# A change to a kernel

A Trainium2 kernel in raw Bass. Each change is traced through the code before it is run; then its result is given, and at the end why.

## The inputs

The reference program's inputs, by name, type and shape:

~~~text
L0_attn_x: float32 [2, 1024, 512]
L0_attn_Wq: float32 [16, 32, 32]
L0_attn_Wdkv: float32 [16, 128, 32]
L0_attn_Wuk: float32 [16, 128, 32]
L0_attn_Wuv: float32 [16, 128, 32]
L0_attn_ln_g: float32 [16, 128]
L0_attn_ln_b: float32 [16, 128]
L0_attn_Wo_h: float32 [16, 32, 32]
L0_attn_Wo: float32 [512, 512]
L0_attn_bo: float32 [512]
L0_ffn_w_gate: float32 [512, 8]
L0_ffn_wi_0: float32 [8, 512, 256]
L0_ffn_wi_1: float32 [8, 512, 256]
L0_ffn_wo: float32 [8, 256, 512]
L0_c: float32 [2, 512]
L0_wmod: float32 [512, 3072]
L1_attn_Wqkv: float32 [512, 1536]
L1_attn_bqkv: float32 [1536]
L1_attn_Wo: float32 [512, 512]
L1_attn_bo: float32 [512]
L1_ffn_W1: float32 [2048, 512]
L1_ffn_W2: float32 [512, 2048]
L1_ffn_W3: float32 [2048, 512]
L1_c: float32 [2, 512]
L1_wmod: float32 [512, 3072]
~~~

## The kernel

This version passes the check below. Parts that the changes do not touch are left out, as marked.

~~~python
from contextlib import ExitStack
import concourse.bass as bass
import numpy as np
from concourse import mybir
P = 128
B, S, D = 2, 1024, 512
TOK = B * S
NT = TOK // P
KC = D // P
H, HD, LAT = 16, 32, 128
HG = P // HD
QB = S // P
QC = 512
NH = S // QC
# ... lines 15 to 23 left out
FR = mybir.dt.float32r
# ... lines 25 to 53 left out
class Modulation:
    SLOTS = 8
    def __init__(self, t, sem):
        self.cT = t.at("cT", [P, 2, KC, B], F32, 128)
        self.sT = t.at("sT", [P, 2 * KC * B], F32, 129)
        self.wide = t.at("mod_wide", [P, 2 * KC, HD], F32, 130)
        self.rows = [t.at(f"mod_rows{layer}", [P, 6, D], F32, (32, 144)[layer]) for layer in range(2)]
        self.pick = t.at("mod_pick", [P, B, P], F32, 143)
        self.masks = t.at("masks", [P, P], F32, 138)
        self.sel = t.at("mod_sel", [P, B], F32, 131)
        self.t1 = t.at("gate_abs", [P, D], F32, 139)
        self.t2 = t.at("gate_sign", [P, D], F32, 141)
        self.ring = [t.at(f"wmod_ring{i}", [P, KC, D], F32, 64 + 8 * i) for i in range(self.SLOTS)]
        self.s_w = [sem(f"mod_w{i}") for i in range(self.SLOTS)]
        self.s_const, self.s_c = sem("mod_const"), sem("mod_c")
        self.s_silu, self.s_pick, self.s_ps = (sem(n) for n in ("mod_silu", "mod_pick", "mod_ps"))
        self.s_ev, self.s_tr, self.s_chain, self.s_out = (
            [sem(f"mod_{n}{layer}") for layer in range(2)] for n in ("ev", "tr", "chain", "out"))
# ... lines 72 to 78 left out
def modulation(nc, t, m, psum, layer, prefetch=None):
    wide, sel = m.wide, m.sel
    cT, sT, t1, t2, masks, ring, s_w, rows, pick = m.cT, m.sT, m.t1, m.t2, m.masks, m.ring, m.s_w, m.rows[layer], m.pick
# ... lines 82 to 89 left out
            def _(sp):
                sp.dma_start(t.const[:, :], t.d_const[:, 0:C_NEG]).then_inc(s_const, 16)
                sp.dma_start(masks[:, :], t.d_const[:, C_NEG:C_TRI]).then_inc(s_const, 16)
                for l in range(2):
                    for b in range(B):
                        src = t.d_c[l][b, :].rearrange("(k p) -> p k", p=P)
                        sp.dma_start(cT[:, l, :, b], src, allow_slow_non_contiguous=True).then_inc(s_c, 16)
                m.load(nc, sp, t, 0)
                prefetch(sp)
                m.load(nc, sp, t, 1)
            @block.scalar
            def _(act):
                act.wait_ge(s_c, 64)
                nc.scalar.activation(sT[:, :], cT[:, :, :, :].rearrange("p l k b -> p (l k b)"),
                                     ACT.Silu).then_inc(s_silu, 1)
# ... lines 105 to 164 left out
class LatentLoads:
    def __init__(self, t, sem):
        self.W = {n: t.at("nat_" + n, [P, H * HD], F32, 144 + 2 * i) for i, n in enumerate(("dkv", "uk", "uv"))}
        self.S2 = {n: t.at("nat_" + n, [P, KC, HD], F32, 150 + i) for i, n in enumerate(("q", "o"))}
        self.lng = t.at("lngT", [P, H], F32, 152)
        self.lnb = t.at("lnbT", [P, H], F32, 153)
        self.s_w = sem("lat_w")
# ... lines 172 to 180 left out
def latent_weights(nc, t, lat, sem, psum):
    W, S2, lng, lnb, s_w = lat.W, lat.S2, lat.lng, lat.lnb, lat.s_w
# ... lines 183 to 193 left out
    with nc.Block() as block:
# ... lines 195 to 217 left out
        def _(dve):
# ... lines 219 to 236 left out
            for i, (n, m) in enumerate(pairs):
                nc.vector.tensor_tensor(blk4(mt[n][:, :]), blk4(psum[2 + i][:, :]), blk, ALU.mult)
                nc.vector.tensor_copy(bdt[m][:, :], psum[4 + i][:, :])
                part = psum[6][:, i * KC * HG:(i + 1) * KC * HG].rearrange("p (g a) -> p g a", a=HG)
# ... lines 241 to 251 left out
def layer_norm(nc, ctx, t, sem, psum, x, h, layer, half, name, loaded=None, save=None, tmp=128, prefetch=None, stats_done=False, saved=None, prepare=None):
# ... lines 253 to 259 left out
    with nc.Block() as block:
        @block.sync
        def _(sp):
            if prefetch is not None:
                prefetch()
            if save is not None:
                sp.dma_start(save, x[:, :, :]).then_inc(s_sv if saved is None else saved, 16)
                if saved is None:
                    sp.wait_ge(s_sv, 16)
# ... lines 269 to 294 left out
        def _(pe):
            for g in range(GR):
                pe.wait_ge(s_xn, g + 1)
                if g >= 2:
                    pe.wait_ge(s_ev, 4 * (g - 1))
                for k in range(KC):
                    for i in range(4):
                        mm = nc.tensor.transpose(psum[4 * (g % 2) + k][:, i * P:(i + 1) * P],
                                                 xn[g % 2][:, i, k * P:(k + 1) * P], t.ident)
                mm.then_inc(s_tr, 1)
        @block.scalar
        def _(act):
            act.wait_ge(s_var, 1)
            nc.scalar.activation(std[:, :], std[:, :], ACT.Sqrt).then_inc(s_std, 1)
            if prepare is not None:
                prepare.high(nc.scalar, 0)
            for g in range(GR):
                act.wait_ge(s_tr, g + 1)
                b = g // NH
                for k in range(KC):
                    at = k * B + b
                    dst = h[:, b, k, (g % NH) * QC:(g % NH + 1) * QC] if half == 0 else h[:, g, k, :]
                    nc.scalar.activation(dst, psum[4 * (g % 2) + k][:, :],
                                         ACT.Identity, scale=t.mod[:, layer, 2 * half + 1, at:at + 1],
                                         bias=t.mod[:, layer, 2 * half, at:at + 1]).then_inc(s_ev, 1)
def latent_keys_values(nc, ctx, t, sem, psum, h, k_all, v_all):
# ... lines 321 to 323 left out
    tmp = [t.at(f"lat_tmp{i}", [P, QC], F32, 144 + 2 * i) for i in range(2)]
    rt = t.at("lat_rt", [P, B * KC, QB, HG], F32, 148)
    s_y, s_prod, s_vt, s_rt, s_rtd, s_wide, s_turn, s_rb, s_kraw, s_mul, s_add, s_v, s_vev = (
        sem(f"lkv_{n}") for n in ("y", "prod", "vt", "rt", "rtd", "wide", "turn", "rb", "kraw", "mul", "add", "v",
# ... lines 328 to 336 left out
    with nc.Block() as block:
# ... lines 338 to 380 left out
        def _(dve):
            for n in range(N):
# ... lines 383 to 386 left out
                nc.vector.tensor_tensor(prod[n % 4][:, :], PY[n % 4][:, :], h[:, b, g, c * QC:(c + 1) * QC],
                                        ALU.mult).then_inc(s_prod, 1)
            dve.wait_ge(s_vt, N)
            nc.vector.tensor_scalar(rt[:, :, :, :].rearrange("p i q a -> p (i q a)"), VT[:, 0:N * SUB * HG], EPS,
                                    None, ALU.add).then_inc(s_rt, 1)
            dve.wait_ge(s_rtd, 1)
            nc.vector.reciprocal(rt[:, :, :, :], rt[:, :, :, :]).then_inc(s_rt, 1)
# ... lines 394 to 402 left out
            for n in range(N):
# ... lines 404 to 408 left out
                nc.vector.tensor_tensor(
# ... lines 410 to 412 left out
                    ALU.mult).then_inc(s_vev, 1)
# ... lines 414 to 417 left out
                nc.vector.tensor_tensor(tmp[n % 2][:, :], PK[n % 2][:, :], turned[n % 2][:, :],
                                        ALU.mult).then_inc(s_mul, 1)
        @block.scalar
        def _(act):
            act.wait_ge(s_rt, 1)
            nc.scalar.activation(rt[:, :, :, :], rt[:, :, :, :], ACT.Sqrt).then_inc(s_rtd, 1)
            for n in range(N):
                act.wait_ge(s_turn, n + 1)
                if n >= 2:
                    act.wait_ge(s_mul, n - 1)
                nc.scalar.activation(turned[n % 2][:, :], PT[n % 2][:, :], ACT.Copy).then_inc(s_rb, 1)
                i, c, _, g = place(n)
                act.wait_ge(s_mul, n + 1)
                nc.scalar.activation(k_all[:, i, c * QC:(c + 1) * QC], tmp[n % 2][:, :], ACT.Identity,
                                     bias=t.kb[:, g:g + 1]).then_inc(s_add, 1)
class QkvLoads:
    def __init__(self, t, sem):
        self.w = t.at("wqkv", [P, 3, KC, D], F32, 128)
        self.bias = t.at("bqkv", [P, 3 * KC], F32, 176)
        self.s_w = sem("qkv_w")
    def load(self, sp, t):
        for part in range(3):
            sp.dma_start(self.w[:, part, :, :],
                         t.d_Wqkv.rearrange("(k p) n -> p k n", p=P)[:, :, part * D:(part + 1) * D]
                         ).then_inc(self.s_w, 16)
        sp.dma_start(self.bias[:, :], t.d_bqkv.rearrange("(c p) -> p c", p=P),
                     allow_slow_non_contiguous=True).then_inc(self.s_w, 16)
def project_qkv(nc, t, ld, sem, psum, h, q_all, k_all, v_all):
    w, bias, s_w = ld.w, ld.bias, ld.s_w
# ... lines 447 to 450 left out
    s_whi, s_wlo, s_hhi, s_hlo, s_ps, s_ev, s_vb = (
# ... lines 452 to 457 left out
    def high(T):
        return here(under_q, T + 1) if T + 1 < GR else here(h_lo, 0)
    with nc.Block() as block:
        @block.tensor
        def _(pe):
            for T in range(GR):
                pe.wait_ge(s_hlo, T + 1)
                hi, lo = high(T), here(h_lo, T)
                for o in range(OUTS):
                    n = T * OUTS + o
                    if T == 0 and o in (0, 1, 2 * KC):
                        pe.wait_ge(s_wlo, (1, 2, 3)[(0, 1, 2 * KC).index(o)])
                    if n >= 8:
                        pe.wait_ge(s_ev, n - 7)
                    for k in range(KC):
                        for r, (a, z) in enumerate(((w_hi, hi), (w_hi, lo), (w_lo, hi))):
                            if o < 2 * KC:
                                part, g = parts[o]
# ... lines 476 to 483 left out
        def _(act):
            act.wait_ge(s_w, 64)
            for T in range(GR):
                if T == GR - 1:
                    act.wait_ge(s_ps, OUTS)
                elif T:
                    act.wait_ge(s_ps, (T - 1) * OUTS + 1)
                nc.scalar.activation(high(T), here(h, T), ACT.Copy).then_inc(s_hhi, 1)
                if T == 0:
                    for part in range(3):
                        nc.scalar.activation(w_hi[:, part, :, :], w[:, part, :, :], ACT.Copy).then_inc(s_whi, 1)
        @block.vector
        def _(dve):
            def low(T):
                dve.wait_ge(s_hhi, T + 1)
                nc.vector.tensor_tensor(here(h_lo, T), here(h, T), high(T).bitcast(F32),
                                        ALU.subtract).then_inc(s_hlo, 1)
            def low_weights(part):
                dve.wait_ge(s_whi, part + 1)
                nc.vector.tensor_tensor(w_lo[:, part, :, :], w[:, part, :, :], w_hi[:, part, :, :].bitcast(F32),
                                        ALU.subtract).then_inc(s_wlo, 1)
            scale = float(HD) ** -0.5
            low(0)
            for part in range(3):
                low_weights(part)
            nc.vector.tensor_copy(t.vb[:, :], bias[:, 2 * KC:3 * KC]).then_inc(s_vb, 1)
            for T in range(GR):
                b, c = divmod(T, NH)
                for o in range(OUTS):
                    n = T * OUTS + o
                    dve.wait_ge(s_ps, n + 1)
                    if o < 2 * KC:
                        part, g = parts[o]
                        nc.vector.tensor_scalar((q_all, k_all)[part][:, b * KC + g, c * QC:(c + 1) * QC],
                                                psum[n % 8][:, :], bias[:, part * KC + g:part * KC + g + 1],
                                                scale if part == 0 else 1.0, ALU.add, ALU.mult).then_inc(s_ev, 1)
                    else:
                        nc.vector.tensor_copy(v_all[:, b * KC:(b + 1) * KC, c * 4 + o - 2 * KC, :],
                                              psum[n % 8][:, :].rearrange("p (g c) -> p g c", g=KC)
                                              ).then_inc(s_ev, 1)
# ... lines 524 to 529 stand in the diff
            [(q, c, a) for q in range(4, QB) for c in range(NH) for a in range(HP)]]
N_S1 = len(S1_UNITS[0]) + len(S1_UNITS[1])
N_S2 = NSTEP * HP
# ... lines 533 to 541 left out
RING = 3
# ... lines 543 to 553 left out
def attention(nc, ctx, t, sem, psum, q_all, k_all, v_all, stack_at, name, o_lo, o_hi, ld):
    TAIL = 128
    qs = [t.at(f"{name}_qs{p}", [P, HP, S], FR, stack_at + 16 * p) for p in range(2)]
    ks = [t.at(f"{name}_ks{p}", [P, HP, S], FR, stack_at + 16 * p + 8) for p in range(2)]
    qh, ql, kh, kl = (t.at(f"{name}_{n}", [P, S], FR, TAIL + 4 * i) for i, n in enumerate(("qh", "ql", "kh", "kl")))
    ve = [t.at(f"{name}_ve{p}", [P, QB, HP, 2 * HD], F32, TAIL + 16 + 4 * p) for p in range(2)]
    pt = [t.at(f"{name}_pt{p}", [P, HP, QC], F32, TAIL + 24 + 4 * p) for p in range(PTS)]
    nm = [t.at(f"{name}_nm{p}", [P, 4, 4, HD], F32, TAIL + 40 + 2 * p) for p in range(2)]
    raw = t.at(f"{name}_raw", [P, 2, N_S1], F32, TAIL + 44)
    neg = t.at(f"{name}_negmax", [P, 2, 4, HP], F32, TAIL + 44.25)
# ... lines 564 to 577 stand in the diff
        return PS1[PLACE[n, what] % RING]
    def item_base(i, p, per):
        return i * (2 * per) + p * per
    with nc.Block() as block:
        @block.sync
        def _(sp):
            def stack(i, p):
                sp.wait_ge(s_split, i * 6 + 6)
                for r, (x, y) in enumerate(((qh, kh), (qh, kl), (ql, kh))):
                    for part, to in ((x, qs[p]), (y, ks[p])):
                        for a in range(HP):
                            src = part[64 * p + HD * a:64 * p + HD * a + HD, :].bitcast(F32)
                            sp.dma_start(to[HD * r:HD * r + HD, a, :].bitcast(F32), src).then_inc(s_st[p], 16)
            def result(i, p):
                sp.wait_ge(s_od, item_base(i, p, NH) + NH)
                for r, dst in enumerate((q_all, k_all)):
                    for a in range(HP):
                        sp.dma_start(dst[64 * p + HD * a:64 * p + HD * a + HD, i, :],
                                     res[p][64 * a + HD * r:64 * a + HD * r + HD, :]).then_inc(s_res[p], 16)
            stack(0, 0)
            stack(0, 1)
            for i in range(1, NI):
# ... lines 600 to 603 left out
            for p in range(2):
                sp.wait_ge(s_st[p], NI * 16 * DMAS)
            ld.load(sp)
            for p in range(2):
# ... lines 608 to 615 stand in the diff
                nc.gpsimd.sem_inc(s_seen, 1)
            def high(i):
                held()
                for x, hi in ((q_all, qh), (k_all, kh)):
                    nc.gpsimd.tensor_copy(hi[:, :], x[:, i, :]).then_inc(s_split, 1)
            def low(i, x, hi, lo, c):
                pool.wait_ge(s_split, i * 6 + 2)
                held()
                part = slice(c * QC, (c + 1) * QC)
                nc.gpsimd.tensor_tensor(lo[:, part], x[:, i, part], hi[:, part].bitcast(F32),
                                        ALU.subtract).then_inc(s_split, 1)
            def select(i, p, s):
                c, tb = STEPS[s]
                at = tb * P - c * QC
                pool.wait_ge(s_exp, item_base(i, p, N_S2) + HP * s + HP)
                held()
# ... lines 632 to 642 stand in the diff
                    at = 64 * p + HD * a
                    ins = nc.gpsimd.tensor_copy(ve[p][:, :, a, 0:HD], v_all[:, i, :, at:at + HD])
# ... lines 645 to 649 left out
            def body(i, first, last):
# ... lines 651 to 655 left out
                if not last:
                    for q in range(2):
                        pool.wait_ge(s_st[q], i * (16 * DMAS) + 16 * DMAS)
                    high(i + 1)
                    for c in range(2):
                        low(i + 1, q_all, qh, ql, c)
                for s in range(8, NSTEP):
                    select(i, 0, s)
# ... lines 664 to 670 stand in the diff
                    pool.wait_ge(s_pv, item_base(i, 1, NSTEP))
                    values(i + 1, 0)
# ... lines 673 to 685 stand in the diff
                j = PLACE[n, what] - RING
                if j >= 0:
# ... lines 688 to 764 left out
            for i in range(1, NI - 1):
                body(i, False, False)
            body(NI - 1, False, True)
            for s in range(NSTEP - LAG, NSTEP):
                pv(NI - 1, 1, s)
        @block.scalar
        def _(act):
            def rows(i, p, hf):
                act.wait_ge(s_mt, item_base(i, p, 2) + hf + 1)
                for a in range(HP):
                    ins = nc.scalar.activation(qs[p][3 * HD:P, a, hf * QC:(hf + 1) * QC],
                                               bank(2 * i + p, f"turn{hf}")[64 + HD * a:64 + HD * a + HD, :], ACT.Copy)
                ins.then_inc(s_row, 1)
            def store(i, p, c):
                act.wait_ge(s_pv, item_base(i, p, NSTEP) + (4, 12)[c])
# ... lines 780 to 796 stand in the diff
                        u = HP * s + a
                        act.wait_ge(s_s2, item_base(i, p, N_S2) + u + 1)
# ... lines 799 to 808 left out
            for x, hi in ((q_all, qh), (k_all, kh)):
                nc.scalar.activation(hi[:, :], x[:, 0, :], ACT.Copy).then_inc(s_split, 1)
# ... lines 811 to 814 left out
            body(0, True, False)
            for i in range(1, NI - 1):
# ... lines 817 to 826 stand in the diff
                units = S1_UNITS[0] + S1_UNITS[1]
                for u in range(u0, u1):
# ... lines 829 to 832 left out
                    if c == q // 4:
                        nc.vector.tensor_tensor_reduce(out=here, in0=here, in1=t.neg_row[:, QC - n:QC], scale=-1.0,
                                                       scalar=3e38, op0=ALU.add, op1=ALU.min,
# ... lines 836 to 839 left out
                    for hf, end in enumerate((8, 24)):
                        if u + 1 == end:
                            parts(i, p, hf)
            def parts(i, p, hf):
# ... lines 844 to 846 left out
                else:
                    m = neg[:, p, :, :]
                    both = raw[:, p, 8:24].rearrange("p (q c a) -> p q c a", c=NH, a=HP)
# ... lines 850 to 852 left out
                    dve.wait_ge(s_mt, item_base(i, p, 2) + hf - 1)
                hi, lo = nm[hf][:, :, 2:4, 0], nm[hf][:, :, 2:4, 1]
# ... lines 855 to 871 stand in the diff
                    part = slice(c * QC, (c + 1) * QC)
                    nc.vector.tensor_tensor(lo[:, part], x[:, 0, part], hi[:, part].bitcast(F32),
                                            ALU.subtract).then_inc(s_split, 1)
# ... lines 875 to 877 left out
            maxima(0, 0, 0, N_AHEAD)
            def body(i, last):
# ... lines 880 to 904 stand in the diff
        self.bo = t.at(f"{name}_bo", [P, D], F32, 144)
        self.s_w, self.s_b, self.s_whi, self.s_wlo, *self.s_x = t.s_proj[layer]
        self.x, self.x_src, self.d_Wo, self.d_bo = x, x_src, d_Wo, d_bo
    def load(self, sp):
        sp.dma_start(self.wo[:, :, :], self.d_Wo.rearrange("(k p) n -> p k n", p=P)).then_inc(self.s_w, 16)
# ... lines 910 to 927 stand in the diff
                                     "add"))
    with nc.Block() as block:
# ... lines 930 to 935 stand in the diff
                late_load(sp)
                sp.wait_ge(s_ps, NT)
                late.load(sp, late.LATE)
        @block.tensor
# ... lines 940 to 950 stand in the diff
                    pe.wait_ge(s_vbb, 2)
                    for k in range(KC):
                        for r, (v, w) in enumerate(((vbb_hi, wo_hi), (vbb_hi, wo_lo), (vbb_lo, wo_hi))):
                            mm = nc.tensor.matmul(psum[4][:, :], v[:, k, :], w[:, k, :],
                                                  start=(k == 0 and r == 0), stop=(k == KC - 1 and r == 2))
                    mm.then_inc(s_bp, 1)
        @block.vector
        def _(dve):
            wide = t.vb[:, :].unsqueeze(2).broadcast_to([P, KC, P])
            nc.vector.tensor_copy(vbb_hi[:, :, :], wide).then_inc(s_vbb, 1)
            dve.wait_ge(s_vbb, 1)
            nc.vector.tensor_tensor(vbb_lo[:, :, :], wide, vbb_hi[:, :, :].bitcast(F32), ALU.subtract).then_inc(s_vbb, 1)
            dve.wait_ge(s_bp, 1)
            dve.wait_ge(s_b, 16)
# ... lines 965 to 974 stand in the diff
                if n >= 3:
                    dve.wait_ge(s_add, n - 2)
                    nc.vector.bn_stats(t.stats[:, n - 3, :], x[:, n - 3, :]).then_inc(s_stats, 1)
# ... lines 978 to 986 stand in the diff
                nc.gpsimd.tensor_tensor(x[:, n, :], x[:, n, :], tmp[n % TMPS][:, :], ALU.add).then_inc(s_add, 1)
class SparseExperts:
# ... lines 989 to 994 left out
    def __init__(self, t, sem, d_wgate, d_wi, d_wo, d_rows, d_outs):
        self.d_wgate, self.d_wi, self.d_wo, self.d_rows, self.d_outs = d_wgate, d_wi, d_wo, d_rows, d_outs
        self.raw = [t.at(f"moe_wi{e}", [P, KC * 2 * M], F32, 64 + 8 * e) for e in range(E)]
        self.lo = t.at("moe_wi_lo", [P, E, KC * 2 * M], FR, 64)
        self.hi = t.at("moe_wi_hi", [P, E, KC * 2 * M], FR, 0)
        self.wg = t.at("rt_wg", [P, KC, HD], F32, self.ROUTE + 12.25)
        self.const = t.at("rt_const", [P, C_END - C_TRI], F32, self.ROUTE + 12.75)
        self.s_saved, self.s_early, self.s_whi, self.s_wlo = (
            sem(f"moe_{n}") for n in ("saved", "early", "whi", "wlo"))
        self.s_wi = [sem(f"moe_wi{i}") for i in range(E)]
        self.d_const = t.d_const
# ... lines 1006 to 1008 left out
    def high(self, act, group):
        for e in self.GROUPS[group]:
            act.wait_ge(self.s_wi[e], 16)
            if e in self.EARLY:
                act.wait_ge(self.s_saved, 16)
            act.activation(self.hi[:, e, :], self.raw[e][:, :], ACT.Copy).then_inc(self.s_whi, 1)
    def low(self, dve, group):
        for e in self.GROUPS[group]:
            dve.wait_ge(self.s_whi, self.ORDER.index(e) + 1)
            dve.tensor_tensor(self.lo[:, e, :], self.raw[e][:, :], self.hi[:, e, :].bitcast(F32),
                              ALU.subtract).then_inc(self.s_wlo, 1)
# ... lines 1020 to 1022 left out
def sparse_experts(nc, t, sem, psum, moe, h, x, d_res):
    W, R = moe.WORK, moe.ROUTE
# ... lines 1025 to 1052 left out
    RING = 4
# ... lines 1054 to 1063 left out
    wo_hi = [t.at(f"moe_wohi{i}", [P, 2, D], FR, W + 32 + 8 * i) for i in range(3)]
# ... lines 1065 to 1074 left out
    (s_xt, s_xhi, s_xlo, s_up, s_act, s_hid, s_ht, s_hhi, s_hlo, s_ohi, s_olo, s_down, s_out) = (
        sem(f"moe_{n}") for n in ("xt", "xhi", "xlo", "up", "act", "hid", "ht", "hhi", "hlo", "ohi", "olo", "down",
                                  "out"))
    s_back, s_sum, s_new, s_add, s_stats = (sem(f"moe_{n}") for n in ("back", "sum", "new", "add", "stats"))
# ... lines 1079 to 1081 left out
    with nc.Block() as block:
        @block.sync
        def _(sp):
# ... lines 1085 to 1099 left out
            for g in range(NT // 4):
                sp.dma_start(x[:, 4 * g:4 * g + 4, :], d_res[:, 4 * g:4 * g + 4, :]).then_inc(s_back, 16)
# ... lines 1102 to 1109 left out
        def _(pe):
# ... lines 1111 to 1146 left out
            def turn(j):
                pe.wait_ge(s_in[j % RING], 16 * (j // RING + 1))
# ... lines 1149 to 1173 left out
            def down(j):
                pe.wait_ge(s_hlo, j + 1)
                pe.wait_ge(s_olo, j + 1)
# ... lines 1177 to 1184 left out
            pe.wait_ge(moe.s_wlo, E)
# ... lines 1186 to 1376 left out
        def _(pool):
            pool.wait_ge(s_table, 1)
            for s in range(2):
                part = slice(s * NT, (s + 1) * NT)
# ... lines 1381 to 1399 left out
class FeedForwardBuffers:
    BLK = 2 * P
    NB = F // BLK
    def __init__(self, t, sem, name, kib):
        self.raw = [t.at(f"{name}_w{i}", [P, 3, KC * self.BLK], F32, kib + 24 * i) for i in range(2)]
        self.lo = [t.at(f"{name}_wlo{i}", [P, 3, KC * self.BLK], FR, kib + 24 * i) for i in range(2)]
        self.hi = [t.at(f"{name}_whi{i}", [P, 3, KC * self.BLK], FR, kib + 24 * i + 12) for i in range(2)]
        self.s_w = [sem(f"{name}_w{i}") for i in range(2)]
# ... lines 1408 to 1412 left out
def feed_forward(nc, ctx, t, sem, psum, h, h_lo, h_hi, x, bufs, sources, layer, name, at0, d_gates=None):
# ... lines 1414 to 1418 left out
    tmp = t.at(f"{name}_tmp", [P, 4, D], F32, at0 + 12)
# ... lines 1420 to 1441 left out
    with nc.Block() as block:
# ... lines 1443 to 1460 left out
        def _(pe):
# ... lines 1462 to 1478 left out
            def down(i, g, c):
                jj, T = divmod(g, GR)
                pe.wait_ge(s_lo, chunk(i, g, c) + 1)
                if T == 0 and c == 0:
                    pe.wait_ge(s_wlo, (i * 2 + jj) * 3 + 3)
# ... lines 1484 to 1504 left out
        def _(act):
            def weights(i, jj, which):
                if which == 0:
                    act.wait_ge(bufs.s_w[jj], i * 48 + 48)
                nc.scalar.activation(bufs.hi[jj][:, which, :], bufs.raw[jj][:, which, :],
                                     ACT.Copy).then_inc(s_whi, 1)
# ... lines 1511 to 1515 left out
            def high(i, g, c):
                act.wait_ge(s_prod if gated else s_mul, chunk(i, g, c) + 1)
                nc.scalar.activation(hid_hi[c][:, :], hid[c][:, :], ACT.Copy).then_inc(s_hi, 1)
# ... lines 1519 to 1528 left out
            for T in range(GR):
                if T == 1:
                    weights(0, 0, 2)
                nc.scalar.activation(h_hi[:, T, :, :], h[:, T, :, :], ACT.Copy).then_inc(s_hh, 1)
            loop(nc.scalar, body)
        @block.vector
        def _(dve):
            def weights(i, jj, which):
                dve.wait_ge(s_whi, (i * 2 + jj) * 3 + which + 1)
                nc.vector.tensor_tensor(bufs.lo[jj][:, which, :], bufs.raw[jj][:, which, :], bufs.hi[jj][:, which, :].bitcast(F32),
                                        ALU.subtract).then_inc(s_wlo, 1)
            def product(i, g, c):
# ... lines 1541 to 1545 left out
                nc.vector.tensor_tensor(here, act_t[c][:, :], UP1[c][:, :], ALU.mult).then_inc(s_mul, 1)
                if gated:
# ... lines 1548 to 1551 left out
                    nc.vector.tensor_tensor(here, here, gb[T][:, :], ALU.mult).then_inc(s_prod, 1)
            def residual(i, g, final=False):
                T = g % GR
                dve.wait_ge(s_down, chunk(i, g, 1) + 1)
                for sub in range(SUB):
# ... lines 1557 to 1559 left out
                    nc.vector.tensor_tensor(tmp[:, sub, :], ACC[sub][:, :], t.gate[:, layer, 1, T // NH, :],
                                            ALU.mult).then_inc(s_tmp, 1)
                for sub in range(SUB):
# ... lines 1563 to 1565 left out
                    nc.vector.tensor_tensor(here, here, tmp[:, sub, :], ALU.add).then_inc(s_xa, 1)
# ... lines 1567 to 1583 left out
            for T in range(GR):
# ... lines 1585 to 1587 left out
                nc.vector.tensor_tensor(h_lo[:, T, :, :], h[:, T, :, :], h_hi[:, T, :, :].bitcast(F32),
                                        ALU.subtract).then_inc(s_h_split, 1)
# ... lines 1590 to 1592 left out
        def _(pool):
            def body(i, first, last):
                for g in range(PER):
                    for c in range(2):
                        pool.wait_ge(s_hi, chunk(i, g, c) + 1)
                        nc.gpsimd.sem_inc(s_seen, 1)
                        nc.gpsimd.tensor_tensor(hid_lo[c][:, :], hid[c][:, :],
                                                hid_hi[c][:, :].bitcast(F32), ALU.subtract).then_inc(s_lo, 1)
            loop(nc.gpsimd, body)
def ffn_weights(nc, ctx, t, sem, psum, wd, nat, s_nat, spare, store):
# ... lines 1603 to 1607 left out
    with nc.Block() as block:
        @block.sync
        def _(sp):
            for m in range(NBL):
                j = order[2 * m] // 2
                sp.wait_ge(s_hev, m + 1)
                sp.wait_ge(s_dev, m + 1)
                sp.dma_start(store[j, :, :, :], wd[:, 2 * j:2 * j + 2, :]).then_inc(s_st, 16)
        @block.tensor
        def _(pe):
            def hadamard(n):
                c = order[n]
                eighth = done[2] + 2 * (c % 8) + (2 if c >= 8 else 1)
                pe.wait_ge(s_bd, eighth)
                if n >= 8:
                    pe.wait_ge(s_dev if c % 2 else s_hev, n // 2 - 3)
                nc.tensor.matmul(psum[n % 8][:, :], t.had, nat[:, c, :], start=True, stop=True).then_inc(s_had, 1)
            for n in range(FC):
                hadamard(n)
        def product(eng, n):
            eng.wait_ge(s_had, n + 1)
            c = order[n]
            if c % 2 == 0:
                nc.scalar.activation(wd[:, c, :], psum[n % 8][:, :], ACT.Copy).then_inc(s_hev, 1)
# ... lines 1632 to 1634 left out
        def _(act):
            for n in range(0, FC, 2):
                product(act, n)
        def butterfly(eng, mine, cols):
            eng.wait_ge(s_nat, 16 * 4)
            for st in range(4):
# ... lines 1641 to 1645 left out
                for a in range(FC // (2 * w)):
                    at = 2 * d * a if st < 3 else a
                    lo, hi = src[:, at:at + w, cols], src[:, at + d:at + d + w, cols]
                    eng.tensor_tensor(dst[:, at:at + w, cols], lo, hi, ALU.add).then_inc(mine, 1)
                    eng.tensor_tensor(dst[:, at + d:at + d + w, cols], lo, hi, ALU.subtract).then_inc(mine, 1)
        @block.vector
        def _(dve):
            butterfly(dve, s_bd, slice(0, D))
            for n in range(1, FC, 2):
                product(dve, n)
# ... lines 1656 to 1658 left out
def build(nc, d, d_const, d_out):
    ctx = ExitStack()
    with ctx:
        t = Shared()
        def sb(name, shape, dt=F32):
            return ctx.enter_context(nc.sbuf_tensor(name, shape, dt))
        sems = ExitStack()
        used = []
        def sem(name):
            used.append(sems.enter_context(nc.semaphore(name)))
            return used[-1]
        t.s_in = [ctx.enter_context(nc.semaphore(f"moe_in{i}")) for i in range(4)]
# ... lines 1671 to 1676 stand in the diff
        t.had = t.const[:, C_HAD:C_HAD + P]
        t.blk4 = t.const[:, C_BLK:C_BLK + P:HD]
        t.neg_row = sb("neg_row", [P, QC], BF16)
        t.avg = sb("avg", [P, P])
        t.mod = sb("mod", [P, 2, 4, KC * B])
        t.gate = sb("gate", [P, 2, 2, B, D])
# ... lines 1683 to 1689 left out
        def at(name, shape, dt, kib):
            return nc.alloc_sbuf_tensor_at(name, shape, dt, offset=base + int(kib * 1024))
        t.at = at
# ... lines 1693 to 1698 left out
        d_x = d["L0_attn_x"].rearrange("b (n p) d -> p (b n) d", p=P)
        d_res = nc.dram_tensor("x_mid", [P, NT, D], F32, kind="Internal").ap()
        d_rows = nc.dram_tensor("token_rows", [TOK, D], F32, kind="Internal").ap()
        d_outs = nc.dram_tensor("pair_outs", [2 * TOK + 2 * P, D], F32, kind="Internal").ap()
# ... lines 1703 to 1709 left out
                def _(sp):
                    sp.dma_start(d_y, x[:, :, :]).then_inc(s, 16)
                    sp.wait_ge(s, 16)
# ... lines 1713 to 1715 left out
            def _(dve):
                nc.vector.memset(t.eps[:, :], EPS).then_inc(s_eps, 1)
                dve.wait_ge(s_eps, 1)
# ... lines 1719 to 1723 left out
                def _(sp):
                    sp.sem_clear(range(numbers[0], numbers[-1] + 1))
# ... lines 1726 to 1728 left out
        h = region("h_l0a", 32, [P, B, KC, S])
# ... lines 1730 to 1733 left out
        def first_loads(sp):
            lat.load(sp, t)
            load_x(sp, x, d_x, s_x)
        modulation(nc, t, mod, psum, 0, prefetch=first_loads)
        latent_weights(nc, t, lat, sem, psum)
        layer_norm(nc, ctx, t, sem, psum, x, h, 0, 0, "ln0a", loaded=s_x, tmp=144)
        modulation(nc, t, mod, psum, 1)
        k_all = region("k_l0", 64, [P, B * KC, S])
        v_all = region("v_l0", 96, [P, B * KC, QB, P])
# ... lines 1743 to 1750 stand in the diff
        output_projection(nc, ctx, t, sem, psum, o_lo, o_hi, ld, 0, "op0", late=moe, late_load=lambda sp: moe.load(sp, moe.EARLY))
        h = region("h_l0b", 128, [P, NT // 4, KC, QC])
        layer_norm(nc, ctx, t, sem, psum, x, h, 0, 1, "ln0b", tmp=160, stats_done=True, save=d_res, saved=moe.s_saved,
                   prefetch=lambda: moe.early(nc.sync), prepare=moe)
        sparse_experts(nc, t, sem, psum, moe, h, x, d_res)
        renew()
        h = region("h_l1a", 32, [P, B, KC, S])
        qkv = QkvLoads(t, sem)
        layer_norm(nc, ctx, t, sem, psum, x, h, 1, 0, "ln1a", save=d_res, tmp=64, stats_done=True,
                   prefetch=lambda: qkv.load(nc.sync, t))
        q_all, k_all = region("q_l1", 0, [P, B * KC, S]), region("k_l1", 64, [P, B * KC, S])
# ... lines 1762 to 1769 stand in the diff
            for j in range(4):
                sp.dma_start(nat[:, 4 * j:4 * j + 4, :], d["L1_ffn_W2"][:, 4 * j:4 * j + 4, :]).then_inc(s_nat, 16)
        output_projection(nc, ctx, t, sem, psum, o_lo, o_hi, ld, 1, "op1", load_w2)
        wd, spare = region("ffn_wd", 96, [P, FC, D]), region("ffn_spare", 128, [P, FC, D])
        blocks = [d["L1_ffn_W1"], d["L1_ffn_W3"],
                  nc.dram_tensor("ffn_down", [F // (2 * P), P, 2, D], F32, kind="Internal").ap()]
        stored = ffn_weights(nc, ctx, t, sem, psum, wd, nat, s_nat, spare, blocks[2])
        h = region("h_l1b", 0, [P, NT // 4, KC, QC])
        h_lo, h_hi = (at(f"h_l1b_{n}", [P, NT // 4, KC, QC], FR, kib) for n, kib in (("lo", 0), ("hi", 64)))
# ... lines 1779 to 1785 left out
        layer_norm(nc, ctx, t, sem, psum, x, h, 1, 1, "ln1b", tmp=64, stats_done=True, prefetch=first_blocks)
        feed_forward(nc, ctx, t, sem, psum, h, h_lo, h_hi, x, bufs, hidden_block, 1, "ffn", 144)
        finish(x)
_INS = ["L0_attn_x", "L0_attn_Wq", "L0_attn_Wdkv", "L0_attn_Wuk", "L0_attn_Wuv", "L0_attn_ln_g", "L0_attn_ln_b",
        "L0_attn_Wo_h", "L0_attn_Wo", "L0_attn_bo", "L0_ffn_w_gate", "L0_ffn_wi", "L0_ffn_wo",
# ... lines 1791 to 1825 left out
~~~

## The check

Each version is built for the chip and then run in the instruction-level simulator with its race detector on. The run must end, and the outputs must be finite and agree with the reference within bounds. A version can fail by a data race, a semaphore race, a deadlock, NaN or inf, wrong values, a read of memory that it has not written, or a refusal by the build. The simulator fills memory that was never written with NaN and refuses most reads of bytes that still belong to an earlier tile.

## Change 1, to the kernel above

~~~diff
--- before.py
+++ after.py
@@ -524,6 +524,9 @@
                     if o == 2 and T + 1 < GR:
                         low(T + 1)
 HP = 2
+NI = B * KC
+CUT = 2
+PIECE = QC // CUT
 STEPS = [(c, tb) for c in range(NH) for tb in range(4 * c + 4)]
 NSTEP = len(STEPS)
 S1_UNITS = [[(q, 0, a) for q in range(4) for a in range(HP)],
@@ -564,14 +567,10 @@
     res = [t.at(f"{name}_res{p}", [P, S], F32, TAIL + 44.5 + 4 * p) for p in range(2)]
     PS1, PS2, POD = (psum[0], psum[1], psum[7]), psum[2:5], psum[5:7]
     s_st = [sem(f"{name}_stack{p}") for p in range(2)]
-    s_res = [sem(f"{name}_res{p}") for p in range(2)]
+    s_res, s_inv, s_div, s_ohi, s_olo = ld.s_res, ld.s_inv, ld.s_div, ld.s_ohi, ld.s_olo
     (s_seen, s_split, s_ve, s_init, s_s1, s_max, s_nm, s_mt, s_row, s_s2, s_exp, s_sel, s_pv, s_od, s_nch) = (sem(f"{name}_{n}") for n in (
          "seen", "split", "ve", "init", "s1", "max", "nm", "mt", "row", "s2", "exp", "sel", "pv", "od", "nch"))
-    s_inv, s_div, s_ohi, s_olo = (sem(f"{name}_{n}") for n in ("inv", "div", "ohi", "olo"))
-    NI = B * KC
     DMAS = 12
-    CUT = 2
-    PIECE = QC // CUT
     ORDER = ring_order(2 * NI - 1)
     PLACE = {what: j for j, what in enumerate(ORDER)}
     def bank(n, what):
@@ -608,8 +607,6 @@
                 result(NI - 1, p)
             sp.wait_ge(s_s2, NI * 2 * N_S2)
             ld.load_x(sp)
-            for p in range(2):
-                sp.wait_ge(s_res[p], NI * 4 * 16)
         @block.gpsimd
         def _(pool):
             def held():
@@ -632,11 +629,6 @@
                 here = pt[s % PTS][:, :, at:at + P]
                 nc.gpsimd.affine_select(here, here, pattern=[[0, HP], [1, P]], compare_op=ALU.is_ge, fill=0.0,
                                         base=0, channel_multiplier=-1).then_inc(s_sel, 1)
-            def low_part(i, c):
-                pool.wait_ge(s_ohi, i * NH + c + 1)
-                part = slice(c * QC, (c + 1) * QC)
-                nc.gpsimd.tensor_tensor(o_lo[:, i, part], q_all[:, i, part], o_hi[:, i, part].bitcast(F32),
-                                        ALU.subtract).then_inc(s_olo, 1)
             def values(i, p):
                 held()
                 for a in range(HP):
@@ -664,7 +656,7 @@
                     if not last and s < 10:
                         low(i + 1, k_all, kh, kl, s - 8)
                 if i >= 2:
-                    low_part(i - 2, 1)
+                    ld.low_part(nc.gpsimd, i - 2, 1)
                 for s in range(4):
                     select(i, 1, s)
                 if not last:
@@ -673,13 +665,11 @@
                 for s in range(8, NSTEP):
                     select(i, 1, s)
                 if i >= 1:
-                    low_part(i - 1, 0)
+                    ld.low_part(nc.gpsimd, i - 1, 0)
             body(0, True, False)
             for i in range(1, NI - 1):
                 body(i, False, False)
             body(NI - 1, False, True)
-            low_part(NI - 2, 1)
-            low_part(NI - 1, 0)
         @block.tensor
         def _(pe):
             def bank_free(n, what):
@@ -780,17 +770,13 @@
                 if c == 0 and not (isinstance(i, int) and i == 0):
                     act.wait_ge(s_res[p], i * 64)
                 nc.scalar.activation(res[p][:, c * QC:(c + 1) * QC], POD[c][:, :], ACT.Copy).then_inc(s_od, 1)
-            def high_part(i, c):
-                act.wait_ge(s_div, (i * NH + c + 1) * CUT)
-                part = slice(c * QC, (c + 1) * QC)
-                nc.scalar.activation(o_hi[:, i, part], q_all[:, i, part], ACT.Copy).then_inc(s_ohi, 1)
             def item(i, p, prev, nxt):
                 for s, (c, tb) in enumerate(STEPS):
                     at = max(0, tb * P - c * QC)
                     if s == 9 and p == 0 and i >= 2:
-                        high_part(i - 2, 1)
+                        ld.high_part(nc.scalar, i - 2, 1)
                     if s == 9 and p == 1 and i >= 1:
-                        high_part(i - 1, 0)
+                        ld.high_part(nc.scalar, i - 1, 0)
                     if s >= PTS or prev is not None:
                         act.wait_ge(s_pv, item_base(i, p, NSTEP) + s - PTS + 1)
                     for a in range(HP):
@@ -817,10 +803,6 @@
                 body(i, False, False)
             body(NI - 1, False, True)
             store(NI - 1, 1, 1)
-            ld.high(nc.scalar)
-            high_part(NI - 2, 1)
-            for c in range(NH):
-                high_part(NI - 1, c)
         @block.vector
         def _(dve):
             def maxima(i, p, u0, u1):
@@ -855,17 +837,6 @@
                 nc.vector.tensor_copy(hi.bitcast(FR), m).then_inc(s_nch, 1)
                 dve.wait_ge(s_nch, item_base(i, p, 3) + (1, 3)[hf])
                 nc.vector.tensor_tensor(lo, m, hi, ALU.subtract).then_inc(s_nm, 1)
-            def share(i, c):
-                for p in range(2):
-                    dve.wait_ge(s_res[p], (i + 1) * 64)
-                for u in range(CUT):
-                    part = slice(c * QC + u * PIECE, c * QC + (u + 1) * PIECE)
-                    nc.vector.reciprocal(k_all[:, i, part], k_all[:, i, part]).then_inc(s_inv, 1)
-                for u in range(CUT):
-                    part = slice(c * QC + u * PIECE, c * QC + (u + 1) * PIECE)
-                    dve.wait_ge(s_inv, (i * NH + c) * CUT + u + 1)
-                    nc.vector.tensor_tensor(q_all[:, i, part], q_all[:, i, part], k_all[:, i, part],
-                                            ALU.mult).then_inc(s_div, 1)
             dve.wait_ge(s_split, 2)
             for x, hi, lo in ((q_all, qh, ql), (k_all, kh, kl)):
                 for c in range(2):
@@ -880,25 +851,21 @@
                 for it, nxt in (((i, 0), (i, 1)), ((i, 1), None if last else (i + 1, 0))):
                     maxima(*it, N_AHEAD, N_S1)
                     if it[1] == 0 and i >= 2:
-                        share(i - 2, 1)
+                        ld.share(nc.vector, i - 2, 1)
                     if it[1] == 1 and i >= 1:
-                        share(i - 1, 0)
+                        ld.share(nc.vector, i - 1, 0)
                     if nxt is not None:
                         maxima(*nxt, 0, N_AHEAD)
             body(0, False)
             for i in range(1, NI - 1):
                 body(i, False)
             body(NI - 1, True)
-            ld.low(nc.vector)
-            share(NI - 2, 1)
-            share(NI - 1, 0)
-            share(NI - 1, 1)
-            dve.wait_ge(s_ohi, NI * NH)
-            part = slice(QC, 2 * QC)
-            nc.vector.tensor_tensor(o_lo[:, NI - 1, part], q_all[:, NI - 1, part], o_hi[:, NI - 1, part].bitcast(F32),
-                                    ALU.subtract).then_inc(s_olo, 1)
+            ld.split(nc.vector)
+            ld.share(nc.vector, NI - 2, 1)
 class ProjectionLoads:
-    def __init__(self, t, name, layer, d_Wo, d_bo, x, x_src):
+    def __init__(self, t, name, layer, d_Wo, d_bo, x, x_src, o, o_lo, o_hi, den):
+        self.o, self.o_lo, self.o_hi, self.den = o, o_lo, o_hi, den
+        self.s_inv, self.s_div, self.s_ohi, self.s_olo, *self.s_res = t.s_share[layer]
         self.wo = t.at(f"{name}_wo", [P, KC, D], F32, 128)
         self.wo_lo = t.at(f"{name}_wo_lo", [P, KC, D], FR, 128)
         self.wo_hi = t.at(f"{name}_wo_hi", [P, KC, D], FR, 136)
@@ -910,18 +877,38 @@
     def load_x(self, sp):
         for g in range(NT // 4):
             sp.dma_start(self.x[:, 4 * g:4 * g + 4, :], self.x_src[:, 4 * g:4 * g + 4, :]).then_inc(self.s_x[g], 16)
-    def high(self, act):
-        act.wait_ge(self.s_w, 16)
-        act.activation(self.wo_hi[:, :, :], self.wo[:, :, :], ACT.Copy).then_inc(self.s_whi, 1)
-    def low(self, dve):
+    def split(self, dve):
+        dve.wait_ge(self.s_w, 16)
+        dve.tensor_copy(self.wo_hi[:, :, :], self.wo[:, :, :]).then_inc(self.s_whi, 1)
         dve.wait_ge(self.s_whi, 1)
         dve.tensor_tensor(self.wo_lo[:, :, :], self.wo[:, :, :], self.wo_hi[:, :, :].bitcast(F32),
                           ALU.subtract).then_inc(self.s_wlo, 1)
+    def share(self, dve, i, c):
+        for p in range(2):
+            dve.wait_ge(self.s_res[p], (i + 1) * 64)
+        for u in range(CUT):
+            part = slice(c * QC + u * PIECE, c * QC + (u + 1) * PIECE)
+            dve.reciprocal(self.den[:, i, part], self.den[:, i, part]).then_inc(self.s_inv, 1)
+        for u in range(CUT):
+            part = slice(c * QC + u * PIECE, c * QC + (u + 1) * PIECE)
+            dve.wait_ge(self.s_inv, (i * NH + c) * CUT + u + 1)
+            dve.tensor_tensor(self.o[:, i, part], self.o[:, i, part], self.den[:, i, part],
+                              ALU.mult).then_inc(self.s_div, 1)
+    def high_part(self, act, i, c):
+        act.wait_ge(self.s_div, (i * NH + c + 1) * CUT)
+        part = slice(c * QC, (c + 1) * QC)
+        act.activation(self.o_hi[:, i, part], self.o[:, i, part], ACT.Copy).then_inc(self.s_ohi, 1)
+    def low_part(self, pool, i, c):
+        pool.wait_ge(self.s_ohi, i * NH + c + 1)
+        part = slice(c * QC, (c + 1) * QC)
+        pool.tensor_tensor(self.o_lo[:, i, part], self.o[:, i, part], self.o_hi[:, i, part].bitcast(F32),
+                           ALU.subtract).then_inc(self.s_olo, 1)
 def output_projection(nc, ctx, t, sem, psum, o_lo, o_hi, ld, layer, name, prefetch=None, late=None, late_load=None):
     bo, x, s_b, s_x, wo_hi, wo_lo = ld.bo, ld.x, ld.s_b, ld.s_x, ld.wo_hi, ld.wo_lo
     shift = t.at(f"{name}_shift", [P, D], F32, 170)
-    vbb_hi, vbb_lo = (t.at(f"{name}_vbb_{n}", [P, KC, P], FR, 172 + 2 * i) for i, n in enumerate(("hi", "lo")))
+    vbb_hi, vbb_lo = (t.at(f"{name}_vbb_{n}", [P, KC, P], FR, 146 + 2 * i) for i, n in enumerate(("hi", "lo")))
     TMPS = 4
+    RING = psum[0:4] + psum[5:8]
     tmp = [t.at(f"{name}_tmp{i}", [P, D], F32, 152 + 2 * i) for i in range(TMPS)]
     s_stats, s_vbb, s_bp, s_shift, s_ps, s_sum, s_tmp, s_add = (
         sem(f"{name}_{n}") for n in ("stats", "vbb", "bp", "shift", "ps", "sum", "tmp",
@@ -930,6 +917,7 @@
         @block.sync
         def _(sp):
             sp.dma_start(bo[:, :], ld.d_bo.rearrange("(o n) -> o n", o=1).broadcast_to([P, D])).then_inc(s_b, 16)
+            sp.wait_ge(ld.s_div, NI * NH * CUT)
             if prefetch is not None:
                 prefetch(sp)
             if late is not None:
@@ -940,11 +928,16 @@
         def _(pe):
             for n in range(NT):
                 b, q = divmod(n, QB)
-                if n >= 4:
-                    pe.wait_ge(s_sum, n - 3)
+                if n == 0:
+                    pe.wait_ge(ld.s_wlo, 1)
+                    pe.wait_ge(ld.s_olo, (NI - 1) * NH - 1)
+                if b == B - 1 and q % 4 == 0:
+                    pe.wait_ge(ld.s_olo, (NI - 1) * NH + q // 4 + 1)
+                if n >= len(RING):
+                    pe.wait_ge(s_sum, n - len(RING) + 1)
                 for k in range(KC):
                     for r, (o, w) in enumerate(((o_hi, wo_hi), (o_hi, wo_lo), (o_lo, wo_hi))):
-                        mm = nc.tensor.matmul(psum[n % 4][:, :], o[:, b * KC + k, q * P:(q + 1) * P], w[:, k, :],
+                        mm = nc.tensor.matmul(RING[n % len(RING)][:, :], o[:, b * KC + k, q * P:(q + 1) * P], w[:, k, :],
                                               start=(k == 0 and r == 0), stop=(k == KC - 1 and r == 2))
                 mm.then_inc(s_ps, 1)
                 if n == 0:
@@ -965,10 +958,13 @@
             nc.vector.tensor_tensor(shift[:, :], psum[4][:, :], bo[:, :], ALU.add).then_inc(s_shift, 1)
             dve.wait_ge(s_shift, 1)
             for n in range(NT):
+                if n in (1, 3):
+                    ld.share(nc.vector, NI - 1, n // 2)
                 dve.wait_ge(s_ps, n + 1)
                 if n >= TMPS:
                     dve.wait_ge(s_add, n - TMPS + 1)
-                nc.vector.tensor_tensor(tmp[n % TMPS][:, :], psum[n % 4][:, :], shift[:, :], ALU.add).then_inc(s_sum, 1)
+                nc.vector.tensor_tensor(tmp[n % TMPS][:, :], RING[n % len(RING)][:, :], shift[:, :],
+                                        ALU.add).then_inc(s_sum, 1)
                 dve.wait_ge(s_sum, n + 1)
                 nc.vector.tensor_tensor(tmp[n % TMPS][:, :], tmp[n % TMPS][:, :], t.gate[:, layer, 0, n // QB, :],
                                         ALU.mult).then_inc(s_tmp, 1)
@@ -978,9 +974,17 @@
             dve.wait_ge(s_add, NT)
             for n in range(NT - 3, NT):
                 nc.vector.bn_stats(t.stats[:, n, :], x[:, n, :]).then_inc(s_stats, 1)
+        @block.scalar
+        def _(act):
+            ld.high_part(nc.scalar, NI - 2, 1)
+            for c in range(NH):
+                ld.high_part(nc.scalar, NI - 1, c)
         @block.gpsimd
         def _(pool):
+            ld.low_part(nc.gpsimd, NI - 2, 1)
             for n in range(NT):
+                if n in (3, 5):
+                    ld.low_part(nc.gpsimd, NI - 1, n // 5)
                 if n % 4 == 0:
                     pool.wait_ge(s_x[n // 4], 16)
                 pool.wait_ge(s_tmp, n + 1)
@@ -1671,6 +1675,8 @@
         t.s_st = [ctx.enter_context(nc.semaphore(f"moe_st{i}")) for i in range(2)]
         t.s_proj = [[ctx.enter_context(nc.semaphore(f"proj{layer}_{n}"))
                      for n in ("w", "b", "whi", "wlo", *(f"x{g}" for g in range(NT // 4)))] for layer in range(2)]
+        t.s_share = [[ctx.enter_context(nc.semaphore(f"share{layer}_{n}"))
+                      for n in ("inv", "div", "ohi", "olo", "res0", "res1")] for layer in range(2)]
         psum = [ctx.enter_context(nc.psum_tensor(f"bank{i}", [P, QC], F32)) for i in range(8)]
         t.const = sb("const", [P, C_NEG])
         t.ident, t.blk = t.const[:, C_ID:C_ID + P], t.const[:, C_BLK:C_BLK + P]
@@ -1743,8 +1749,8 @@
         latent_keys_values(nc, ctx, t, sem, psum, h, k_all, v_all)
         q_all = h[:, :, :, :].rearrange("p b k s -> p (b k) s")
         x = region("x_l0b", 0, [P, NT, D])
-        ld = ProjectionLoads(t, "op0", 0, d["L0_attn_Wo"], d["L0_attn_bo"], x, d_x)
         o_lo, o_hi = at("o_lo_l0", [P, B * KC, S], FR, 32), at("o_hi_l0", [P, B * KC, S], FR, 96)
+        ld = ProjectionLoads(t, "op0", 0, d["L0_attn_Wo"], d["L0_attn_bo"], x, d_x, q_all, o_lo, o_hi, k_all)
         attention(nc, ctx, t, sem, psum, q_all, k_all, v_all, 0, "at0", o_lo, o_hi, ld)
         renew()
         moe = SparseExperts(t, sem, d["L0_ffn_w_gate"], d["L0_ffn_wi"], d["L0_ffn_wo"], d_rows, d_outs)
@@ -1762,8 +1768,8 @@
         v_all = region("v_l1", 96, [P, B * KC, QB, P])
         project_qkv(nc, t, qkv, sem, psum, h, q_all, k_all, v_all)
         x = region("x_l1b", 32, [P, NT, D])
-        ld = ProjectionLoads(t, "op1", 1, d["L1_attn_Wo"], d["L1_attn_bo"], x, d_res)
         o_lo, o_hi = at("o_lo_l1", [P, B * KC, S], FR, 0), at("o_hi_l1", [P, B * KC, S], FR, 96)
+        ld = ProjectionLoads(t, "op1", 1, d["L1_attn_Wo"], d["L1_attn_bo"], x, d_res, q_all, o_lo, o_hi, k_all)
         attention(nc, ctx, t, sem, psum, q_all, k_all, v_all, 32, "at1", o_lo, o_hi, ld)
         nat, s_nat = region("ffn_nat", 64, [P, FC, D]), sem("ffn_nat_loaded")
         def load_w2(sp):
~~~

### Trace

**Step 1. Hunks in order.**
1. `NI = B * KC`, `CUT = 2`, `PIECE` become module constants, with the same values 8, 2, 256.
2. `s_res, s_inv, s_div, s_ohi, s_olo` now come from `ld`, and the local definitions go.
3. SP in attention loses the final wait for `s_res[p]` at NI*4*16 = 512.
4. Pool: `low_part` moves to `ld`; (6,1) and (7,0) leave the attention tail.
5. Act: `high_part` moves to `ld`; `ld.high`, (6,1), (7,0), (7,1) leave the tail.
6. DVE: `share` moves; the tail is now `ld.split` and `share(6,1)`. The DVE low part of (7,1) goes.
7. `ProjectionLoads` gains `o, o_lo, o_hi, den` and the methods.
8. Projection: `vbb` moves from 172 to 146 KiB; `RING` has seven banks; SP waits for `s_div` 32; PE waits on `s_wlo` and `s_olo`; DVE runs share 7; there is a new scalar block; Pool gets three low parts.
9. `t.s_share`: six semaphores for each layer. Both constructor calls move below `o_lo, o_hi`.

**Step 2. Names and arguments.** The signature ends `x, x_src, o, o_lo, o_hi, den`; the calls pass `x, d_x, q_all, o_lo, o_hi, k_all`, and the `d_res` form for layer 1. The order matches. The unpacking `s_inv, s_div, s_ohi, s_olo, *s_res` meets "inv, div, ohi, olo, res0, res1", so `s_res` is a list of two. `psum[0:4] + psum[5:8]` joins two list slices; `psum` is built as a list.

**Step 3. Semaphore life.** Layer 0 calls `renew()` between attention and projection, and result DMAs may still be in flight. Could a clear hit them? `s_share` is entered on `ctx` before any `sem()` call, outside `used`. The clear covers `numbers[0]` to `numbers[-1]`; how numbers are formed is left out, but `t.s_proj` is allocated in the same place and already crosses `renew()` with loads in flight. Each layer has its own set, so counts start at 0. Twelve persistent semaphores are added and six leave attention; the total cannot be formed from the printed lines.

**Step 4. Source of the unfinished DMAs.** `result(7,p)` reads `res[p]`, 4 KiB each from 128+44.5 = 172.5 to 180.5 KiB, and writes item 7 of `q_all` and `k_all`. Who can write 172.5–180.5 after attention now? The old `vbb` at 172–176 would have; the new one is 146–150. `shift` is 170–172, `bo` 144–146, `tmp` 152–160, and `wo_lo`/`wo_hi` 128–144. None meets `res`. `vbb` lies over `ve` (144–152), whose readers are PE instructions of the attention block; `values` writes are consumed by them. That block has ended, as the old `bo` load at 144 also requires. Later SP loads wait for `s_div` 32, which follows both `s_res` waits at 512.

**Step 5. Split on DVE.** `dve.wait_ge(self.s_w, 16)`, then `tensor_copy` from 128–136 to 136–144. Are `kh` and `kl` (136–144) still being read? SP issues `ld.load` only after `s_st[p]` reaches `NI * 16 * DMAS` for both p, so every stack DMA has landed; Pool's `low` reads of them precede those stacks through `s_split`. The copy writes FR, a rounding output on DVE as for `vbb_hi`. `wait_ge(s_whi, 1)` then guards the same-engine read, and `wo_lo` overwrites `wo` element for element. PE waits `s_wlo` 1, which covers both.

**Step 6. Counts of inv and div.** Attention shares run (0,0) at i=1 p=1, (0,1) and (1,0) at i=2, up to (5,1) and (6,0) at i=7, then (6,1). For (6,1) the wait is `s_inv` (12+1)*2+1 = 27 and 28; 26 were made before. It leaves `s_div` 28. In projection `n in (1, 3)` gives `n // 2` = 0 and 1: (7,0) waits 29, 30 and (7,1) waits 31, 32. Total 32 = `NI * NH * CUT`, so SP's wait is reachable.

**Step 7. High and low.** Act in attention ends after (6,0), `s_ohi` = 13. Projection (6,1) waits `s_div` 28, (7,0) waits 30, (7,1) waits 32; `s_ohi` reaches 16. Pool in attention ends after (6,0), `s_olo` = 13. Then (6,1) waits `s_ohi` 14; at n=3, `3 // 5` = 0 waits 15; at n=5, 1 waits 16. The formerly DVE-made (7,1) part is thus supplied once. In layer 0 `o_lo` and `q_all` share 32–64, in layer 1 0–32. The in-place write of one half follows Act's read through `s_ohi`, and the other half is disjoint.

**Step 8. PE needs.** n=0 waits `s_olo` 7*2-1 = 13: items 0–3 for b=0 are complete at 8. Does n=8 see everything? It needs c=0 of items 4–7 and waits 14+0+1 = 15, which is (7,0) done. n=12, q=4, waits 16 = (7,1), for columns 512 onward. n=9–11 stay within column 511. All increments on `s_olo` are Pool's, and each completed part is ordered behind the previous by program order; a part's cores own the same partitions throughout.

**Step 9. PSUM ring.** n=7 goes to `RING[0]`, bank 0, waits `s_sum` 1, the read of n=0. n=10 goes to bank 3 and waits 4; n=15 goes to `RING[1]` and waits 9, the read of n=8. Bank 4 holds only the bias sum, outside the ring. DVE reads index with the same `n % len(RING)` and wait `s_ps` n+1. Each DVE add has one PSUM tensor.

**Step 10. Cycle hunt.** DVE needs `s_bp` first; PE sends it after n=0, needing only `s_wlo` 1, `s_olo` 13 and `vbb`. DVE at n=1 needs the result DMAs, already issued. Act then serves 15. Pool at n=3 waits for 15, made after DVE n=1. DVE at n=3 has no Pool wait; it makes share (7,1), so Pool at n=5 gets 16. DVE at n=4 waits `s_add` 1 and at n=6 waits 3, both before Pool's stop at n=5. PE at n=8 wants `s_olo` 15 and `s_sum` 2: available. No cycle.

**Step 11. SP prefetch.** Layer 1 writes `nat` at 64–96 over `k_all`. The last readers are the multiplies counted by `s_div`; 32 closes it. Layer 0's EARLY list is left out; its loads lie in the 64–128 raw area and come behind the same wait, no earlier than before the change. LATE still waits `s_ps` 16, after the last reads of `o_hi`.

**Step 12. Weighing.** No fault follows from the printed lines. The riskiest new access is the overwriting of `k_all` by prefetch beside the deferred division; `sp.wait_ge(ld.s_div, NI * NH * CUT)` closes it. Next is `res` read past the block, closed by `vbb` at 146. The unseen semaphore total and `renew` lines remain. The forecast is a pass.

Verdict before the run: it passes the check (chance of passing: 86 in 100).

### Result

The version passed the check. It also gave the right result on a Trainium2 chip.

## Why change 1 passed

A near version failed with a data race:

~~~text
RaceCondition: Single-core race (core 0)
WRITE(op0_vbb_hi_6923) without proper synchronization with prior op READ(at0_res0_1327) that updates share0_res0 to 464, but this WRITE only waited on share0_res0 >= 448. The prior op is SDMA packets on HWDGE queue of SP (qSPDynamicHW) engines 0,1,2,3,4,5,6,7,8,9,10,11,12,13,14,15 (#278 on engine 0).
Prior Instruction I-1628 :  SP DMACopy wait:S[at0_od]>=30 out=[dt.float32@h_l0a_67_set+7168:[[8192, 32], [1, 1024]]] in=[dt.float32@at0_res0_1327_set:[[1024, 32], [1, 1024]]] queue=qSPDynamicHW mode=Copy oob_is_err=True cce_op=AluOpType.bypass single_packet=False ant_dge_precooked=False  update:S[share0_res0]+=16
[cut]
~~~

From that version to this one:

~~~diff
--- before.py
+++ after.py
@@ -907,5 +907,5 @@
     bo, x, s_b, s_x, wo_hi, wo_lo = ld.bo, ld.x, ld.s_b, ld.s_x, ld.wo_hi, ld.wo_lo
     shift = t.at(f"{name}_shift", [P, D], F32, 170)
-    vbb_hi, vbb_lo = (t.at(f"{name}_vbb_{n}", [P, KC, P], FR, 172 + 2 * i) for i, n in enumerate(("hi", "lo")))
+    vbb_hi, vbb_lo = (t.at(f"{name}_vbb_{n}", [P, KC, P], FR, 146 + 2 * i) for i, n in enumerate(("hi", "lo")))
     TMPS = 4
     RING = psum[0:4] + psum[5:8]
~~~

The easiest place to break is the hand-over from attention to projection. Attention's SP block no longer ends with `sp.wait_ge(s_res[p], NI * 4 * 16)`, so the item 7 result DMAs may still be reading `res` when projection starts. `res` runs from 128 + 44.5 = 172.5 to 180.5 KiB.

The first vector instruction of projection is the copy into `vbb_hi`. It comes before `ld.share(nc.vector, NI - 1, n // 2)`, whose waits reach 512. By then DVE has waited only for (6 + 1) * 64 = 448, in `share(6, 1)`.

The near version kept `vbb` at `172 + 2 * i`. There `vbb_hi` (172 to 174) and `vbb_lo` (174 to 176) both lie over `res0` (172.5 to 176.5). The message names that pair: the write of `op0_vbb_hi` against an SP copy out of `at0_res0` that brings `share0_res0` to 464 = 448 + 16. That copy waited for `at0_od` >= 30, which is 7 * 4 + 2, so it belongs to item 7.

With `146 + 2 * i` the two buffers lie at 146 to 150, over the old `ve`, away from `res`. The rule comes from the message: an engine's write over bytes that an SP DMA reads needs a wait that covers that earlier read. The DMA page agrees that only the full increment of a DMA means its data has landed. The near version on a chip is not run.

The trace in hindsight. The forecast was right. Step 4 decided it: it placed `res` at 172.5 to 180.5 and named the old `vbb` as the buffer that would have met it. Step 10 is false in "DVE at n=3 has no Pool wait": the loop also has `dve.wait_ge(s_add, n - 2)`, which is 1 there. Its "DVE at n=4 waits `s_add` 1 and at n=6 waits 3" leaves out that same wait, which is 2 at n=4 and 4 at n=6. None of these makes a cycle, since share (7,1) heads trip 3 and Pool stops next at n=5. Step 3 left `renew` and the semaphore total open, and step 11 placed the EARLY loads without their printed list. The run settles the total and shows no fault at those places.

To carry over. When a closing wait for DMAs is moved out of one block into a later one, list the bytes those DMAs still read and write, and check every buffer that the later block reads or writes before the moved wait.
